# A change to a kernel

A Trainium2 kernel in raw Bass. Each change is traced through the code before it is run; then its result is given, and at the end why.

## The inputs

The reference program's inputs, by name, type and shape:

~~~text
x: float32 [4, 256, 256]
ctx_1024: float32 [4, 256, 128]
g_xattn: float32 [2]
g_ffn: float32 [2]
L0_xattn_Wq: float32 [128, 128]
L0_xattn_bq: float32 [128]
L0_xattn_Wk: float32 [128, 128]
L0_xattn_bk: float32 [128]
L0_ffn_gate_w: float32 [1408, 256]
L0_ffn_down_w: float32 [256, 704]
L0_ffn_gate_norm_w: float32 [256]
L0_ffn_down_norm_w: float32 [704]
L1_xattn_Wq: float32 [256, 2048]
L1_xattn_Wk: float32 [128, 2048]
L1_xattn_Wv: float32 [128, 2048]
L1_xattn_Wo: float32 [2048, 256]
L1_xattn_gq: float32 [128]
L1_xattn_gk: float32 [128]
L1_ffn_gate_w: float32 [64, 256]
L1_ffn_gu_w: float32 [64, 128, 256]
L1_ffn_dp_w: float32 [64, 256, 64]
L1_ffn_sh_gate_w: float32 [64, 256]
L1_ffn_sh_up_w: float32 [64, 256]
L1_ffn_sh_down_w: float32 [256, 64]
L1_ffn_sh_gate1_w: float32 [1, 256]
~~~

## The kernel

This version passes the check below. Parts that the changes do not touch are left out, as marked.

~~~python
from contextlib import ExitStack
import concourse.bass as bass
from concourse import mybir
F32 = mybir.dt.float32
F32R = mybir.dt.float32r
BF16 = mybir.dt.bfloat16
ALU = mybir.AluOpType
ACT = mybir.ActivationFunctionType
AX = mybir.AxisListType
P = 128
BATCH, SEQ, HID, CDIM = 4, 256, 256, 128
TOK = BATCH * SEQ
TILES = TOK // P
KH = HID // P
# ... lines 15 to 22 left out
EPAIRS = EXPERTS // 2
# ... lines 24 to 32 left out
def flamingo_kernel(nc, x_tok, ctx_tok, ctxT, qk0, bias0, gains, gate_wT, down_wT, down_tail,
                    norm_g1, norm_g2, gqk, head_qk, head_vo, router_w, expert_w, shared_w,
                    shared_down, outT, w_rows):
    with ExitStack() as ctx:
# ... lines 37 to 40 left out
        pairs = [ctx.enter_context(nc.psum_tensor(f"bank{2 * i}", [P, 2, 512], F32)) for i in range(4)]
        bank = [pairs[i // 2][:, i % 2, :] for i in range(8)]
# ... lines 43 to 56 left out
        tg = sb("tg", [P, 4])
# ... lines 58 to 112 left out
        l_hvo, l_out = [sem("l_hvo0"), sem("l_hvo1")], sem("l_out")
# ... lines 114 to 160 left out
        PIECES = (slice(0, SEQ), slice(SEQ, 2 * SEQ), slice(2 * SEQ, 4 * SEQ))
# ... lines 162 to 208 left out
        inter_hi, inter_lo = sd("inter_hi", [P, 2, 512], F32R), sd("inter_lo", [P, 2, 512], F32R)
        s_hi, s_lo = sd("s_hi", [P, KH, 2, EI], F32R), sd("s_lo", [P, KH, 2, EI], F32R)
        sdn_hi, sdn_lo = sd("sdn_hi", [P, HID], F32R), sd("sdn_lo", [P, HID], F32R)
        xT_end = sd("xT_end", [P, KH, TOK])
        final = sd("final", [P, 2, 2, 512])
# ... lines 214 to 222 left out
        t_G, t_U, t_SU, t_W, t_D, t_F, a_silu, a_Ihi, a_Ehi, v_mul1, v_mul2, v_Ilo, v_Elo, v_out = (sem(n) for n in (
            "t_G", "t_U", "t_SU", "t_W", "t_D", "t_F", "a_silu", "a_Ihi", "a_Ehi", "v_mul1", "v_mul2", "v_Ilo", "v_Elo",
            "v_out"))
        GB, UB = 6, 7
        ACC = [[0, 4], [1, 5]]
# ... lines 228 to 232 left out
        def bank4(i):
            return bank[i][:, :].rearrange("p (a n) -> p a n", a=2)
# ... lines 235 to 240 left out
        e_hi, e_lo = front_hi, front_lo
# ... lines 242 to 244 left out
        def split_mm(pe, out, l_hi, l_lo, r_hi_, r_lo_, start, stop):
            pe.matmul(out, l_hi, r_hi_, start=start, stop=False, skip_group_check=True)
            pe.matmul(out, l_hi, r_lo_, start=False, stop=False, skip_group_check=True)
            return pe.matmul(out, l_lo, r_hi_, start=False, stop=stop, skip_group_check=True)
        @block.sync
        def _(sp):
# ... lines 251 to 277 left out
            load_qk(2)
            sp.wait_ge(v_Wlo, 2)
            load_qk(3)
            load_vo(3)
            load_vo(4)
            sp.wait_ge(v_Wlo, 3)
            load_qk(4)
            load_vo(5)
            load_vo(6)
            load_vo(7)
            sp.wait_ge(v_Wlo, 4)
            load_qk(5)
            sp.wait_ge(v_Wlo, 5)
            load_qk(6)
            sp.wait_ge(g_Wlo, 1)
            load_qk(PAIRS - 1)
            for q in range(2):
                sp.wait_ge(g_Wlo, 4 + 3 * q)
                sp.dma_start(e_raw(q), expert_w[q]).then_inc(l_exp[q], 16)
            sp.wait_ge(t_M, PAIRS)
            sp.dma_start(e_raw(2), expert_w[2]).then_inc(l_exp[2], 16)
            def spread_rows(r, e, t):
                for h in range(2):
                    row = w_rows[bass.ds(e * 2 + h, 1), t * 512:(t + 1) * 512].rearrange("a n -> (a n)")
                    sp.dma_start(w_all[h * EI:(h + 1) * EI, r, :],
                                 row.partition_broadcast(EI)).then_inc(l_wall[r], 16)
            def keep_rows(half):
                sp.wait_ge(a_wk, half + 1)
                sp.dma_start(w_rows[:, half * 512:(half + 1) * 512], w_keep[0:EXPERTS, half, :]).then_inc(l_wrows, 16)
                sp.wait_ge(l_wrows, half * 16 + 16)
            def load_expert(r, e):
                sp.dma_start(e_raw(r),
                             expert_w[bass.ds(e, 1)].rearrange("a p n -> (a p) n")).then_inc(l_exp[r], 16)
            keep_rows(0)
            sp.wait_ge(t_K, GROUPS)
            for q in range(2):
                spread_rows(q, q, 0)
            sp.wait_ge(t_Y, 2 * (GROUPS - PAIRS + 4))
            load_expert(3, 3)
            for q in range(2, 4):
                spread_rows(q, q, 0)
            def first_half(q, r):
                sp.wait_ge(v_Elo, q - 5)
                load_expert(r, q)
                sp.wait_ge(v_mul2, q - 3)
                spread_rows(r, q, 0)
            for q in range(4, 6):
                sp.wait_ge(g_Elo, q - 3)
                load_expert(q - 4, q)
                sp.wait_ge(v_mul2, q - 3)
                spread_rows(q - 4, q, 0)
            for q in range(6, 24):
                first_half(q, q % 4)
            keep_rows(1)
            def move_x(a, b):
                to = xT_end[32 * (b % 4):32 * (b % 4) + 32, b // 4, :].rearrange("p (t n) -> p t n", t=TILES)
                sp.dma_start(to[:, :, 32 * a:32 * a + 32],
                             x_blocks[32 * a:32 * a + 32, :, 32 * b:32 * b + 32]).then_inc(l_xT, 16)
            for q in range(24, EPAIRS):
                first_half(q, q % 4)
                if q >= EPAIRS - 4:
                    sp.wait_ge(v_xT, 4)
                    move_x(q % 4, 0)
            def second_half(e, r):
                sp.wait_ge(v_Elo, e + (EPAIRS - 5))
                load_expert(r, e)
                sp.wait_ge(v_mul2, e + (EPAIRS - 3 if isinstance(e, int) and e < 4 else EPAIRS - 1))
                spread_rows(r, e, 1)
            for e in range(16):
                second_half(e, e % 4)
                if e < 12:
                    move_x(2 * e % 4, 1 + e // 2)
                    move_x(2 * e % 4 + 1, 1 + e // 2)
                else:
                    move_x(e % 4, 7)
            with sp.Fori(4, EPAIRS // 4 - 1) as i:
                for r in range(4):
                    second_half(i * 4 + r, r)
            for hb in range(2):
                sp.wait_ge(v_out, hb + 1)
# ... lines 358 to 367 stand in the diff
            pool.memset(ident[:, :], 0.0).then_inc(pool_const, 1)
            pool.memset(minus_half[:, :], -0.5).then_inc(pool_const, 1)
            pool.memset(minus_magic[:, :], -MAGIC).then_inc(pool_const, 1)
            pool.wait_ge(pool_const, 4)
            pool.affine_select(out=ident[:, :], in_=ident[:, :], compare_op=ALU.not_equal, fill=1.0, base=0,
                               pattern=[[-1, P]], channel_multiplier=1).then_inc(pool_const, 1)
            def power(asked, k, src, dst, n, done):
                pool.wait_ge(asked, k + 1)
                pool.tensor_tensor(dst, src, minus_half[:, 0:n], ALU.pow).then_inc(done, 1)
            def both_w(p):
                pool.wait_ge(l_hqk[p % 2], (p // 2) * 16 + 16)
                link_g(pool, pool.tensor_scalar(w_hi(p), raw[:, p % 2, :], 1.0, 0.0, ALU.mult, ALU.add))
                pool.tensor_tensor(w_lo(p), raw[:, p % 2, :], f(w_hi(p)), ALU.subtract).then_inc(g_Wlo, 1)
            def low_w(p, piece):
                c = slice(piece * 2 * P, (piece + 1) * 2 * P)
                pool.wait_ge(a_Whi, p)
                pool.tensor_tensor(w_lo(p)[:, c], raw[:, p % 2, c], f(w_hi(p)[:, c]),
                                   ALU.subtract).then_inc(g_Wlo, 1)
            def root_0(b):
                c = slice(2 * b, 2 * b + 2)
                pool.wait_ge(v_pw1, b + 1)
                pool.tensor_scalar(negm[:, c], mv[:, c, 0], -1.0, 0.0, ALU.mult, ALU.add)
                pool.tensor_scalar(vare[:, c], mv[:, c, 1], 1.0, EPS, ALU.mult, ALU.add).then_inc(g_va0, 1)
            def power_0(b):
                c = slice(2 * b, 2 * b + 2)
                pool.wait_ge(g_va0, b + 1)
                pool.tensor_tensor(rstd[:, c], vare[:, c], minus_half[:, 0:2], ALU.pow).then_inc(g_pw1, 1)
            def root_1(b):
                c = slice(2 * b, 2 * b + 2)
                pool.wait_ge(v_pw2, b + 1)
                pool.tensor_scalar(tinyB[:, 0, c], mv[:, c, 1], 1.0 + EPS, EPS * EPS, ALU.mult,
                                   ALU.add).then_inc(g_pw2, 1)
            def power_1(b):
                c = slice(2 * b, 2 * b + 2)
                pool.wait_ge(g_pw2, 2 * b + 1)
                pool.tensor_tensor(tinyB[:, 1, c], tinyB[:, 0, c], minus_half[:, 0:2], ALU.pow).then_inc(g_pw2, 1)
            def root_2(b):
                c = slice(2 * b, 2 * b + 2)
                pool.wait_ge(a_h1, 2 * b + 2)
                pool.tensor_scalar(tinyB[:, 5, c], sumh[:, c], 1.0 / INTER, EPS, ALU.mult, ALU.add).then_inc(g_pw3, 1)
            def power_2(b):
                c = slice(2 * b, 2 * b + 2)
                pool.wait_ge(g_pw3, 2 * b + 1)
                pool.tensor_tensor(tinyB[:, 6, c], tinyB[:, 5, c], minus_half[:, 0:2], ALU.pow).then_inc(g_pw3, 1)
            def root_3(b):
                c = slice(2 * b, 2 * b + 2)
                pool.wait_ge(v_pw1, b + BATCH + 1)
                pool.tensor_scalar(negm[:, c], mv[:, c, 0], -1.0, 0.0, ALU.mult, ALU.add)
                pool.tensor_scalar(vare[:, c], mv[:, c, 1], 1.0, EPS, ALU.mult, ALU.add).then_inc(g_va0, 1)
            def power_3(b):
                c = slice(2 * b, 2 * b + 2)
                pool.wait_ge(g_va0, b + BATCH + 1)
                pool.tensor_tensor(rstd[:, c], vare[:, c], minus_half[:, 0:2], ALU.pow).then_inc(g_pw1, 1)
            def scale_gain(gain, loaded):
                pool.wait_ge(loaded, 16)
                pool.tensor_scalar(gain[:, :], gain[:, :], GAIN, 0.0, ALU.mult, ALU.add).then_inc(g_gain, 1)
            def scale_back_1(b):
                c = slice(2 * b, 2 * b + 2)
                pool.wait_ge(v_sc1, b + 1)
                if b == 0:
                    pool.wait_ge(v_abs, 1)
                    pool.tensor_scalar(wsk[:, 0:1], wsc[:, 0:1], 1.0 / (127.0 * GAIN), 0.0, ALU.mult, ALU.add)
                pool.tensor_tensor(tinyB[:, 8, c], tinyB[:, 3, c], tinyB[:, 1, c], ALU.mult).then_inc(g_sc1, 1)
            def limit_1(b):
                c = slice(2 * b, 2 * b + 2)
                pool.wait_ge(g_sc1, 2 * b + 1)
                pool.tensor_scalar(tinyB[:, 4, c], tinyB[:, 8, c], 127.0, wsk[:, 0:1], ALU.max,
                                   ALU.mult).then_inc(g_sc1, 1)
            def scale_back_2(b):
                c = slice(2 * b, 2 * b + 2)
                pool.wait_ge(v_sc2, 2 * b + 2)
                if b == 0:
                    pool.wait_ge(v_abs, 3)
                    pool.wait_ge(a_tg, 1)
                    pool.tensor_scalar(wsk[:, 1:2], wsc[:, 1:2], 1.0 / (127.0 * GAIN), tg[:, 2:3], ALU.mult, ALU.mult)
                pool.tensor_tensor(tinyB[:, 9, c], amax2[:, c], tinyB[:, 6, c], ALU.mult).then_inc(g_sc2, 1)
            def limit_2(b):
                c = slice(2 * b, 2 * b + 2)
                pool.wait_ge(g_sc2, 2 * b + 1)
                pool.tensor_scalar(tinyB[:, 7, c], tinyB[:, 9, c], 127.0, wsk[:, 1:2], ALU.max,
                                   ALU.mult).then_inc(g_sc2, 1)
            def normalise_0(i):
                pool.wait_ge(g_pw1, i // 2 + 1)
                pool.tensor_scalar(u[:, i, :], x[:, i, :], negm[:, i:i + 1], rstd[:, i:i + 1], ALU.add,
                                   ALU.mult).then_inc(g_u0, 1)
            def normalise_1(i):
                pool.wait_ge(g_pw1, i // 2 + BATCH + 1)
                pool.tensor_scalar(u[:, i, :], x[:, i, :], negm[:, i:i + 1], rstd[:, i:i + 1], ALU.add,
                                   ALU.mult).then_inc(g_u1, 1)
            def round_gate(k):
                pool.wait_ge(v_abs, 2)
                pool.tensor_scalar(gate_raw[:, k, :], gate_raw[:, k, :], wsi[:, 0:1], MAGIC, ALU.mult,
                                   ALU.add).then_inc(g_gr, 1)
# ... lines 461 to 619 left out
            def shared_gate(half):
                pool.wait_ge(a_wexp, 2 * half + 2)
                wait(pool, t_wk, half)
                link_g(pool, pool.tensor_scalar(shg[:, :], shg[:, :], 0.5, 0.5, ALU.mult, ALU.add))
                link_g(pool, pool.tensor_scalar(shcat[:, :, 0].bitcast(F32R), shg[:, :], 1.0, 0.0, ALU.mult, ALU.add))
                pool.tensor_tensor(shcat[:, :, 1].bitcast(F32R), shg[:, :], shcat[:, :, 0],
                                   ALU.subtract).then_inc(g_sg, 1)
            for g in range(AHEAD, GROUPS):
# ... lines 628 to 658 left out
                if g in (27, 29):
                    pool.wait_ge(a_Ehi, q + 1)
                    pool.tensor_tensor(e_lo[:, q, :], e_raw(q), f(e_hi[:, q, :]),
# ... lines 662 to 674 left out
        def _(pe):
# ... lines 676 to 694 left out
            def query_key(i, h, bk):
                c = PIECES[h]
                pe.matmul(bank[bk][:, 0:c.stop - c.start], wqk0[:, i, :], ctxT_raw[:, c],
                          start=True, stop=True).then_inc(t_qkA, 1)
            def warm():
                pe.wait_ge(pool_const, 1)
                for _ in range(9):
                    pe.matmul(bank[4][:, 0:P], ones[:, :], ones[:, :], start=True, stop=True)
# ... lines 703 to 728 left out
            def sum_abs(parts, bk):
                pe.wait_ge(a_abs, parts[-1] + 1)
                for c in parts:
                    mm = pe.matmul(bank[bk][:, 0:1], ones[:, :], absum[:, c:c + 1], start=c == parts[0],
                                   stop=c == parts[-1], skip_group_check=True)
                mm.then_inc(t_abs, 1)
            def turn_q1(i, bk):
                pe.wait_ge(v_r1, i + 1)
                for k in range(KH):
                    mm = pe.transpose(bank[bk][:, k * P:(k + 1) * P], w1[:, i, k * P:(k + 1) * P], ident[:, :])
                mm.then_inc(t_q1, 1)
            def half_up(i, c0, done):
                for c in (c0, c0 + 1):
                    for k in range(KH):
                        mm = pe.matmul(bank[c][:, 0:HALF], qT[:, i % 2, k, :],
# ... lines 744 to 754 left out
            def turn_q2(i, bk):
                pe.wait_ge(v_r2, i + 1)
                for k in range(KI):
                    n = P if k < 5 else TAIL
                    to, c = bk + k // 4, k % 4
                    mm = pe.transpose(bank[to][0:n, c * P:(c + 1) * P], w2[:, i, k * P:k * P + n], ident[:, :])
                mm.then_inc(t_q2, 1)
            def down(i, bk2):
                pe.wait_ge(a_q2, i + 1)
                for k in range(KI):
                    n = P if k < 5 else TAIL
                    mm = pe.matmul(bank[bk2][:, HID:2 * HID], hT[0:n, i % 2, k, :], down_t[0:n, k, :],
                                   start=k == 0, stop=k == KI - 1)
                mm.then_inc(t_y2, 1)
            def project(out, lhs_hi, lhs_lo, c, p, w0, k, last):
                return split_mm(pe, out, lhs_hi[:, c:c + P], lhs_lo[:, c:c + P], w_hi(p)[:, w0:w0 + 256],
# ... lines 771 to 809 left out
            def scores(n):
                pe.wait_ge(v_Qlo, n + 1)
                pe.wait_ge(v_Klo, n + 1)
                for h in range(2):
                    wait(pe, a_exp, n * 4 - 2 + 2 * h)
                    for t in range(2):
                        c = slice(t * P, (t + 1) * P)
                        mm = split_mm(pe, bank4(SBK[h])[:, t, :], qh[:, h, n % 2, c], ql[:, h, n % 2, c],
# ... lines 818 to 832 left out
            def values(g):
# ... lines 834 to 838 left out
                for j in range(2):
                    mm = split_mm(pe, bank4(OBK), ctx_hi[:, 2 * b + j, :], ctx_lo[:, 2 * b + j, :],
                                  attT_hi[:, :, j, :], attT_lo[:, :, j, :], j == 0, j == 1)
                mm.then_inc(t_O, 1)
            def output(g, h):
# ... lines 844 to 849 left out
                for t in range(2):
                    c = slice(t * P, (t + 1) * P)
                    mm = split_mm(pe, bank4(YBK)[:, t, :], o_hi[:, h, c], o_lo[:, h, c],
# ... lines 853 to 855 left out
            def keep_busy(bk, times):
                for _ in range(times):
                    pe.matmul(bank[bk][:, :], ctxT_hi[:, 0:P], ctxT_hi[:, 0:512], start=True, stop=True)
# ... lines 859 to 877 left out
            def turn_weights(half, bk):
                pe.wait_ge(g_sg, 2 + half)
                wait(pe, v_wt, 3 * half)
                for i in range(4):
                    mm = pe.transpose(bank[bk][0:EXPERTS + 2, i * P:(i + 1) * P], chosen_all[:, i, :], ident[:, :])
# ... lines 883 to 889 left out
            def gate_mm(par, t, bk, part, done):
                for k in range(KH):
                    c = part * 256 + k * P
                    mm = split_mm(pe, bank[bk][:, :], e_hi[:, par, c:c + P], e_lo[:, par, c:c + P],
# ... lines 894 to 896 left out
            def experts_down(par, slot, t, s, start=False):
                pe.wait_ge(v_Ilo, s + 1)
                for hb in range(2):
                    c = 512 + hb * P
                    mm = split_mm(pe, bank[ACC[hb][t]][:, :], e_hi[:, par, c:c + P], e_lo[:, par, c:c + P],
                                  inter_hi[:, slot, :], inter_lo[:, slot, :], start, False)
# ... lines 903 to 1164 left out
                if g == 30:
                    pe.wait_ge(v_Klo, GROUPS)
                    gate_mm(0, 0, UB, 1, t_U)
            pe.wait_ge(g_Elo, 2)
            gate(1, 0, 1)
            output(GROUPS - 1, 0)
            output(GROUPS - 1, 1)
            up(1, 0, 1)
            pe.wait_ge(a_exp, 4 * GROUPS)
            experts_down(0, 0, 0, 0, True)
            def step(par, slot, t, s, q):
                pe.wait_ge(v_Elo, q - 1)
                gate(par, t, s)
                up(par, t, s)
            for q in range(2, 24):
                step(q % 4, q % 2, 0, q, q)
                experts_down((q - 1) % 4, (q - 1) % 2, 0, q - 1)
                if q in (8, 11):
                    pe.wait_ge(v_Tlo, 2 * GROUPS)
                    turn_rows_2(2 + q // 11, TBK[q // 11])
                if q == 12:
                    router(1, 0, 2)
                    router(1, 1, 3)
                if q == 20:
                    turn_weights(1, 3)
            with pe.Fori(6, EPAIRS // 4) as i:
                for r in range(4):
                    step(r, r % 2, 0, i * 4 + r, i * 4 + r)
                    experts_down((r - 1) % 4, (r - 1) % 2, 0, i * 4 + r - 1)
            def shared_up(t, bk):
                for k in range(KH):
                    mm = split_mm(pe, bank[bk][:, :], s_hi[:, k, :, :], s_lo[:, k, :, :],
                                  xnT_hi[:, k, t * 512:(t + 1) * 512], xnT_lo[:, k, t * 512:(t + 1) * 512],
                                  k == 0, k == KH - 1)
                mm.then_inc(t_SU, 1)
            def shared_gain(t):
                pe.matmul(bank[2 + t][:, :], ones_r[EXPERTS:EXPERTS + 2, :],
                          shT[EXPERTS:EXPERTS + 2, t * 512:(t + 1) * 512], start=True,
                          stop=True).then_inc(t_W, 1)
            def shared_down_mm(slot, t, s, start):
                pe.wait_ge(v_Ilo, s + 1)
                for hb in range(2):
                    c = slice(hb * P, (hb + 1) * P)
                    pe.matmul(bank[ACC[hb][t]][:, :], sdn_hi[:, c], inter_hi[:, slot, :], start=start, stop=False,
                              skip_group_check=True)
                    mm = pe.matmul(bank[ACC[hb][t]][:, :], sdn_lo[:, c], inter_hi[:, slot, :], start=False,
                                   stop=t == 0, skip_group_check=True)
                    mm.then_inc(t_F, 1)
            pe.wait_ge(a_wk, 3)
            shared_gain(0)
            shared_gain(1)
            pe.wait_ge(g_rw, 6)
            pe.wait_ge(a_silu, EPAIRS)
            shared_up(0, GB)
            pe.wait_ge(v_mul1, EPAIRS)
            shared_up(1, UB)
            experts_down(3, 1, 0, EPAIRS - 1)
            for e in range(4):
                q, s = EPAIRS + e, EPAIRS + 2 + e
                if e == 0:
                    pe.wait_ge(v_mul1, EPAIRS + 1)
                step(e, e % 2, 1, s, q)
                if e == 0:
                    shared_down_mm(0, 0, EPAIRS, False)
                    pe.wait_ge(v_mul2, EPAIRS + 2)
                    shared_down_mm(1, 1, EPAIRS + 1, True)
                else:
                    experts_down(e - 1, (e - 1) % 2, 1, s - 1)
            with pe.Fori(1, EPAIRS // 4 - 1) as i:
                for r in range(4):
                    s = i * 4 + (EPAIRS + 2 + r)
                    step(r, r % 2, 1, s, i * 4 + (EPAIRS + r))
                    experts_down((r - 1) % 4, (r - 1) % 2, 1, s - 1)
            for r in range(3):
                q = 2 * EPAIRS - 4 + r
                step(r, r % 2, 1, q + 2, q)
                experts_down((r - 1) % 4, (r - 1) % 2, 1, q + 1)
            def last_up(cols, bk, part, done):
                for k in range(KH):
                    c = part * 256 + k * P
# ... lines 1245 to 1258 stand in the diff
            pe.wait_ge(v_mul1, 2 * EPAIRS + 1)
            last_up(slice(512, 768), UB, 1, t_U)
            last_up(slice(768, 1024), 2, 0, t_G)
            last_up(slice(768, 1024), 3, 1, t_U)
            experts_down(2, 0, 1, 2 * EPAIRS)
            last_down(0)
            last_down(1)
        @block.scalar
        def _(act):
            def copy_rows(k, j, bk):
                act.wait_ge(t_u, k + 1)
                act.activation(xnT_hi[:, :, j * 256:(j + 1) * 256], bank4(bk), ACT.Copy).then_inc(a_u, 1)
            def copy_rows_0(b, bk):
                act.wait_ge(t_u0, b + 1)
                act.activation(xT[:, :, b * 256:(b + 1) * 256], bank4(bk), ACT.Copy).then_inc(a_x0, 1)
            def copy_qk(i, h, k, bk):
                act.wait_ge(t_qkA, k + 1)
                if k == 0:
                    act.wait_ge(l_small, 32)
                c = PIECES[h]
                act.activation(qkA[:, i, c], bank[bk][:, 0:c.stop - c.start], ACT.Identity,
                               bias=bqk[:, i:i + 1]).then_inc(a_qkA, 1)
            def exp_A(b, bk):
                act.wait_ge(v_mA, b + 1)
                for m in range(2):
                    act.activation(attA[:, b, m, :], bank4(bk)[:, m, :], ACT.Exp, bias=nmA[:, b, m:m + 1],
                                   accum_out=sumA[:, b, m:m + 1]).then_inc(a_eA, 1)
            def copy_att(b, bk):
                act.wait_ge(t_aA, b + 1)
                wait(act, t_oA, b - 1)
                act.activation(attT_A[:, b % 2, :, :], bank4(bk), ACT.Copy).then_inc(a_aA, 1)
            def split_w(p):
                act.wait_ge(l_hqk[p % 2], (p // 2) * 16 + 16)
                act.activation(w_hi(p), raw[:, p % 2, :], ACT.Copy).then_inc(a_Whi, 1)
            def square_k(n, bk):
                act.wait_ge(a_rawK, n + 1)
                for c in range(4):
                    sq = bank[bk][:, c * D:(c + 1) * D]
                    act.activation(sq, sq, ACT.Square,
                                   accum_out=ssq[:, n % 2, 4 + c:5 + c]).then_inc(a_sqK, 1)
            def copy_q1(i, bk):
                act.wait_ge(t_q1, i + 1)
                wait(act, t_z1, i - 1)
                act.activation(qT[:, i % 2, :, :].rearrange("p k n -> p (k n)"), bank[bk][:, 0:HID], ACT.Identity,
                               bias=minus_magic[:, 0:1]).then_inc(a_q1, 1)
            def turn_gate(k):
                act.wait_ge(g_gr, k + 1)
                act.activation(gate_t[:, k, :], gate_raw[:, k, :], ACT.Sign, bias=minus_magic[:, 0:1]).then_inc(a_gw, 1)
            def silu_0(i):
                act.wait_ge(t_y1, i + 1)
                if i == 0:
                    act.wait_ge(a_abs, 3)
                act.wait_ge(g_sc1, i // 2 * 2 + 2)
                wait(act, v_h1, i - 1)
                act.activation(silu_g[:, i % 2, :].rearrange("p (c n) -> p c n", c=2), pairs[0][:, :, 0:HALF],
                               ACT.Silu, scale=tinyB[:, 4, i:i + 1]).then_inc(a_s1, 1)
            def square_h(i):
                act.wait_ge(v_h1, i + 1)
                wait(act, a_h1, i)
                act.activation(junk[:, :], h_raw[:, i % 2, :], ACT.Square, accum_out=sumh[:, i:i + 1]).then_inc(a_h1, 1)
            def copy_q2(i, bk):
                act.wait_ge(t_q2, i + 1)
                wait(act, t_y2, i - 1)
                act.activation(hT[:, i % 2, :, :].rearrange("p k n -> p (k n)"),
                               pairs[bk // 2][:, :, :].rearrange("p a n -> p (a n)")[:, 0:KI * P],
                               ACT.Identity, bias=minus_magic[:, 0:1]).then_inc(a_q2, 1)
            def raw_q(n, bk=QBK):
                act.wait_ge(t_Q, n + 1)
                wait(act, t_TQ, n - 1)
                act.activation(q_raw[:, n % 2, :, :, :].rearrange("p t h d -> p (t h d)"), bank[bk][:, :],
                               ACT.Copy).then_inc(a_rawQ, 1)
            def square_q(n, bk=QBK):
                act.wait_ge(a_rawQ, n + 1)
                wait(act, v_mq, n - 1)
                for c in range(4):
                    sq = bank[bk][:, c * D:(c + 1) * D]
                    act.activation(sq, sq, ACT.Square,
                                   accum_out=ssq[:, n % 2, c:c + 1]).then_inc(a_sqQ, 1)
            def raw_k(n, bk=KBK):
                act.wait_ge(t_K, n + 1)
                wait(act, t_TK, n - 1)
                act.activation(k_raw[:, n % 2, :, :, :].rearrange("p t h d -> p (t h d)"), bank[bk][:, :],
# ... lines 1341 to 1371 left out
            def high_m(p, bk=KBK):
# ... lines 1373 to 1377 left out
                act.activation(m_hi[:, p, :, :], bank4(bk), ACT.Copy, scale=tg[:, 1:2]).then_inc(a_Mhi, 1)
            def whole_m(p, bk):
                act.wait_ge(t_M, p + 1)
                act.activation(m_raw[:, p, :, :], bank4(bk), ACT.Copy, scale=tg[:, 1:2]).then_inc(a_Mhi, 1)
# ... lines 1382 to 1385 left out
            def keep_rows(half, bk):
                act.wait_ge(t_wk, half + 1)
                act.activation(w_keep[0:EXPERTS + 2, half, :], bank[bk][0:EXPERTS + 2, :], ACT.Copy).then_inc(a_wk, 1)
# ... lines 1389 to 1392 left out
            def split_e(q):
                act.wait_ge(l_exp[q % 4], (q // 4) * 16 + 16)
                act.activation(e_hi[:, q % 4, :], e_raw(q % 4), ACT.Copy).then_inc(a_Ehi, 1)
            def silu(slot, s, q):
                act.wait_ge(t_G, q + 1)
                wait(act, v_mul1, s - 1)
                act.activation(gate_s[:, slot, :], bank[GB][:, :], ACT.Silu).then_inc(a_silu, 1)
            def high_inter(slot, s):
                act.wait_ge(v_mul2, s + 1)
                act.activation(inter_hi[:, slot, :], inter[:, slot, :], ACT.Copy).then_inc(a_Ihi, 1)
            def silu_shared(slot, s, t, bk):
                act.wait_ge(t_SU, t + 1)
                act.wait_ge(v_mul1, s - 1)
                act.activation(gate_s[EI:P, slot, :], bank[bk][0:EI, :], ACT.Silu).then_inc(a_silu, 1)
            def high_shared(slot, s):
                act.wait_ge(v_mul2, s + 1)
                act.activation(inter_hi[EI:P, slot, :], inter[EI:P, slot, :], ACT.Copy).then_inc(a_Ihi, 1)
# ... lines 1410 to 1412 left out
            def gates():
                act.wait_ge(l_small, 32)
                act.activation(tg[:, :], gains_raw[:, :], ACT.Tanh).then_inc(a_tg, 1)
# ... lines 1416 to 1433 left out
            def load_table(function):
                act.activation(spare[:, :], tg[:, 0:1], function)
# ... lines 1436 to 1647 left out
            def step(r, slot, s, q, expert_turn):
# ... lines 1649 to 1652 left out
                act.activation(e_hi[:, (r + 2) % 4, :], e_raw((r + 2) % 4), ACT.Copy).then_inc(a_Ehi, 1)
# ... lines 1654 to 1657 left out
            for q in range(2, 24):
                if q == 17:
                    silu(1, q, q)
                    weight_exps(1)
                    act.activation(spare[:, :], tg[:, 0:1], ACT.Silu)
# ... lines 1663 to 1682 left out
            for e in range(4):
                q, s = EPAIRS + e, EPAIRS + 2 + e
                silu(e % 2, s, q)
                if e < 2:
                    act.wait_ge(t_F, 2 * e + 2)
# ... lines 1688 to 1701 left out
            def last_silu(half, bk, s):
                cols = slice(half * 256, (half + 1) * 256)
                act.wait_ge(t_G, 2 * EPAIRS + half)
                act.wait_ge(v_mul1, 2 * EPAIRS)
                act.activation(gate_s[:, 1, cols], bank[bk][:, 0:256], ACT.Silu).then_inc(a_silu, 1)
            def last_high(half, s):
                cols = slice(half * 256, (half + 1) * 256)
                act.wait_ge(v_mul2, s + 1)
                act.activation(inter_hi[:, 1, cols], inter[:, 1, cols], ACT.Copy).then_inc(a_Ihi, 1)
# ... lines 1711 to 1716 left out
        def _(dve):
# ... lines 1718 to 1733 left out
            def ask_rstd(i0, i1, asked):
                dve.tensor_scalar(vare[:, i0:i1], mv[:, i0:i1, 1], EPS, None, ALU.add).then_inc(asked, 1)
# ... lines 1736 to 1739 left out
            def low_rows(k, j, bk):
                dve.wait_ge(a_u, k + 1)
                c = slice(j * 256, (j + 1) * 256)
# ... lines 1743 to 1762 left out
            def add_A(b, bk):
# ... lines 1764 to 1767 left out
                dve.scalar_tensor_tensor(xb, bank4(bk), tg[:, 0:1], xb, ALU.mult, ALU.add).then_inc(v_xA, 1)
# ... lines 1769 to 1780 left out
            def absmax_1(b):
                c = slice(2 * b, 2 * b + 2)
                dve.wait_ge(v_tg, 2 * b + 2)
                dve.tensor_reduce(T[:, 3, c], w1[:, c, :], AX.X, ALU.max, apply_absolute_value=True).then_inc(v_am, 1)
            def inv_max_1(b):
                c = slice(2 * b, 2 * b + 2)
                dve.wait_ge(v_am, 2 * b + 1)
                dve.reciprocal(T[:, 10, c], T[:, 3, c]).then_inc(v_am, 1)
            def scales_1(b):
                c = slice(2 * b, 2 * b + 2)
# ... lines 1791 to 1794 left out
            def round_1(i):
                dve.wait_ge(v_sc1, i // 2 + 1)
                dve.tensor_scalar(w1[:, i, :], w1[:, i, :], T[:, 2, i:i + 1], MAGIC, ALU.mult,
                                  ALU.add).then_inc(v_r1, 1)
            def weight_scale(i, bk, n):
                dve.wait_ge(t_abs, i + 1)
                dve.tensor_scalar(wsc[:, i:i + 1], bank[bk][:, 0:1], 1.0 / n, EPS, ALU.mult,
# ... lines 1802 to 1805 left out
            def round_down():
                dve.wait_ge(v_abs, 4)
                dve.tensor_scalar(down_raw[:, :, :], down_raw[:, :, :], wsi[:, 1:2], MAGIC, ALU.mult,
                                  ALU.add).then_inc(v_dr, 1)
# ... lines 1810 to 1825 left out
            def inv_max_2(b):
                c = slice(2 * b, 2 * b + 2)
                dve.wait_ge(v_amax, 2 * b + 2)
                dve.reciprocal(T[:, 11, c], amax2[:, c]).then_inc(v_sc2, 1)
            def scales_2(b):
                c = slice(2 * b, 2 * b + 2)
# ... lines 1832 to 1835 left out
            def round_2(i):
                dve.wait_ge(v_sc2, i // 2 * 2 + 2)
                dve.tensor_scalar(w2[:, i, :], w2[:, i, :], sc2[:, i:i + 1], MAGIC, ALU.mult,
                                  ALU.add).then_inc(v_r2, 1)
            def add_down(i, bk2):
                dve.wait_ge(t_y2, i + 1)
                dve.wait_ge(g_sc2, i // 2 * 2 + 2)
                dve.scalar_tensor_tensor(x[:, i, :], bank[bk2][:, HID:2 * HID], T[:, 7, i:i + 1], x[:, i, :],
                                         ALU.mult, ALU.add).then_inc(v_xB, 1)
# ... lines 1845 to 1852 left out
            def first_mean_k(n):
                dve.wait_ge(a_sqK, n * 4 + 4)
                wait(dve, g_rk, n)
                dve.tensor_scalar(msq[:, 4:8], ssq[:, n % 2, 4:8], 1.0 / D, EPS, ALU.mult, ALU.add).then_inc(v_mk, 1)
# ... lines 1857 to 1864 left out
            def mean_k(n):
# ... lines 1866 to 1868 left out
                for c in range(4):
                    k = k_raw[:, n % 2, c // 2, c % 2, :]
                    dve.tensor_tensor_reduce(out=k_sq[:, c // 2, c % 2, :], in0=k, in1=k, scale=1.0, scalar=0.0,
                                             op0=ALU.mult, op1=ALU.add,
# ... lines 1873 to 1875 left out
                dve.tensor_scalar(msq[:, 4:8], ssq[:, n % 2, 4:8], 1.0 / D, EPS, ALU.mult, ALU.add).then_inc(v_mk, 1)
            def mean_q(n):
                dve.wait_ge(a_sqQ, n * 4 + 4)
                wait(dve, g_rq, n)
                dve.tensor_scalar(msq[:, 0:4], ssq[:, n % 2, 0:4], 1.0 / D, EPS, ALU.mult, ALU.add).then_inc(v_mq, 1)
# ... lines 1881 to 1897 left out
            def add_output(b):
                dve.wait_ge(t_Y, 16 * b + 16)
                xb = x[:, 2 * b:2 * b + 2, :]
                dve.tensor_tensor(xb, bank4(YBK), xb, ALU.add).then_inc(v_Y, 1)
# ... lines 1902 to 1904 left out
            def low_m(p, bk=KBK):
                dve.wait_ge(a_Mhi, p + 1)
                dve.scalar_tensor_tensor(m_lo[:, p, :, :], bank4(bk), tg[:, 1:2], f(m_hi[:, p, :, :]), ALU.mult,
                                         ALU.subtract).then_inc(v_Mlo, 1)
            def take_logits(half, j, bk):
# ... lines 1910 to 1913 left out
                dve.tensor_tensor(logits[:, 2 * j:2 * j + 2, :], bank4(bk)[:, :, LOGC:2 * LOGC],
                                  logits[:, 2 * j:2 * j + 2, :], ALU.add).then_inc(v_log, 1)
# ... lines 1916 to 1931 left out
            def sum_weights(half):
                dve.wait_ge(a_wexp, 2 * half + 2)
                link(dve, dve.tensor_tensor(chosen[:, :, :], chosen[:, :, :], wexp[:, :, :], ALU.mult))
                link(dve, dve.tensor_reduce(wsum[:, :], chosen[:, :, :], AX.X, ALU.add))
# ... lines 1936 to 1940 left out
            def low_e(q):
                dve.wait_ge(a_Ehi, q + 1)
                dve.tensor_tensor(e_lo[:, q % 4, :], e_raw(q % 4), f(e_hi[:, q % 4, :]),
                                  ALU.subtract).then_inc(v_Elo, 1)
            def split_m(p):
                dve.wait_ge(a_Mhi, p + 1)
                link(dve, dve.tensor_scalar(m_hi[:, p, :, :], m_raw[:, p, :, :], 1.0, 0.0, ALU.mult, ALU.add))
                dve.tensor_tensor(m_lo[:, p, :, :], m_raw[:, p, :, :], f(m_hi[:, p, :, :]),
                                  ALU.subtract).then_inc(v_Mlo, 1)
            def times_up(slot, s, q):
                dve.wait_ge(a_silu, s + 1)
                dve.wait_ge(t_U, q + 1)
                dve.tensor_tensor(prod[:, slot, :], gate_s[:, slot, :], bank[UB][:, :],
                                  ALU.mult).then_inc(v_mul1, 1)
            def shared_times_up(slot, s, bk):
                dve.wait_ge(a_silu, s + 1)
                dve.tensor_tensor(prod[EI:P, slot, :], gate_s[EI:P, slot, :], bank[bk][EI:P, :],
                                  ALU.mult).then_inc(v_mul1, 1)
            def times_shared(slot, s, t):
# ... lines 1960 to 1962 left out
                dve.tensor_tensor(inter[EI:P, slot, :], prod[EI:P, slot, :], bank[2 + t][EI:P, :],
                                  ALU.mult).then_inc(v_mul2, 1)
            def low_shared(slot, s):
                dve.wait_ge(a_Ihi, s + 1)
                dve.tensor_tensor(inter_hi[0:EI, slot, :], inter[EI:P, slot, :], f(inter_hi[EI:P, slot, :]),
                                  ALU.subtract).then_inc(v_Ilo, 1)
# ... lines 1969 to 1973 left out
            def low_inter(slot, s):
                dve.wait_ge(a_Ihi, s + 1)
                dve.tensor_tensor(inter_lo[:, slot, :], inter[:, slot, :], f(inter_hi[:, slot, :]),
                                  ALU.subtract).then_inc(v_Ilo, 1)
# ... lines 1978 to 2271 left out
            def low_parts(r, slot, s, expert):
                low_inter(slot, s)
                dve.wait_ge(a_Ehi, expert + 1)
                dve.tensor_tensor(e_lo[:, (r + 2) % 4, :], e_raw((r + 2) % 4), f(e_hi[:, (r + 2) % 4, :]),
# ... lines 2276 to 2283 left out
            def finish(t):
                for hb in range(2):
                    dve.wait_ge(t_F, 4 * t + hb + 1)
                    dve.scalar_tensor_tensor(final[:, hb, t, :], bank[ACC[hb][t]][:, :], tg[:, 3:4],
                                             xT_end[:, hb, t * 512:(t + 1) * 512], ALU.mult, ALU.add).then_inc(v_out, 1)
            for q in range(2, 24):
                products(q, q % 2, q, q, q // 4)
                if q in (2, 3, 4, 5):
                    link(dve, tile_stats(q + 2, q + 3))
                if q == 5:
                    ask_rstd(4, TILES, v_pw1)
                if q == 6:
                    dve.wait_ge(g_pw1, 2 * BATCH + 3)
                if q in (6, 7, 9, 10):
                    normalise(q - 2 - q // 9, q - 1 - q // 9)
                if q == 14:
                    best_eight(1)
                if q == 15:
                    shift_logits()
                if q == 16:
                    choose()
                if q == 18:
                    sum_weights(1)
                if q == 19:
                    weights()
                if q in (20, 21, 22, 23):
                    t = slice(2 * (q - 20), 2 * (q - 20) + 2)
                    dve.transpose(x_blocks[:, t, :], x[:, t, :]).then_inc(v_xT, 1)
                low_parts(q, q % 2, q, q + 2)
                if q in (8, 11):
                    low_rows(6 + q // 11, 2 + q // 11, TBK[q // 11])
                if q in (12, 13):
                    take_logits(1, q - 12, q - 10)
            with dve.Fori(6, EPAIRS // 4) as i:
                for r in range(4):
                    step(r, r % 2, i * 4 + r, i * 4 + r, i * 4 + (r + 2), i)
            shared_times_up(0, EPAIRS, GB)
            times_shared(0, EPAIRS, 0)
            shared_times_up(1, EPAIRS + 1, UB)
            low_shared(0, EPAIRS)
            times_shared(1, EPAIRS + 1, 1)
            low_shared(1, EPAIRS + 1)
            for e in range(4):
                q, s = EPAIRS + e, EPAIRS + 2 + e
                step(e, e % 2, s, q, q + 2, q // 4)
            with dve.Fori(1, 5) as i:
                for r in range(4):
                    step(r, r % 2, i * 4 + (EPAIRS + 2 + r), i * 4 + (EPAIRS + r), i * 4 + (EPAIRS + r + 2),
                         i + EPAIRS // 4)
            dve.wait_ge(l_xT, 32 * 16)
            finish(0)
            with dve.Fori(5, EPAIRS // 4 - 1) as i:
                for r in range(4):
                    step(r, r % 2, i * 4 + (EPAIRS + 2 + r), i * 4 + (EPAIRS + r), i * 4 + (EPAIRS + r + 2),
                         i + EPAIRS // 4)
            for r in range(3):
                q = 2 * EPAIRS - 4 + r
                if r < 2:
                    step(r, r % 2, q + 2, q, q + 2, q // 4)
                else:
                    last_steps(r, r % 2, q + 2, q, q // 4)
            def last_loaded(half, s):
                cols = slice(half * 256, (half + 1) * 256)
                dve.wait_ge(a_silu, s + 1)
                dve.wait_ge(l_wall[3], EPAIRS // 2 * 32)
                dve.tensor_tensor(prod[:, 1, cols], gate_s[:, 1, cols], w_all[:, 3, cols], ALU.mult).then_inc(v_mul1, 1)
            def last_up(half, bk, s):
                cols = slice(half * 256, (half + 1) * 256)
                dve.wait_ge(v_mul1, s + 1)
                dve.wait_ge(t_U, 2 * EPAIRS + half)
                dve.wait_ge(a_Ihi, 2 * EPAIRS)
                dve.tensor_tensor(inter[:, 1, cols], prod[:, 1, cols], bank[bk][:, 0:256], ALU.mult).then_inc(v_mul2, 1)
            def last_low(half, s):
                cols = slice(half * 256, (half + 1) * 256)
                dve.wait_ge(a_Ihi, s + 1)
                dve.tensor_tensor(inter_lo[:, 1, cols], inter[:, 1, cols], f(inter_hi[:, 1, cols]),
                                  ALU.subtract).then_inc(v_Ilo, 1)
            last_loaded(0, 2 * EPAIRS + 1)
            last_up(0, UB, 2 * EPAIRS + 1)
            last_loaded(1, 2 * EPAIRS + 2)
# ... lines 2364 to 2370 stand in the diff
    from concourse.bass_utils import run_bass_kernel_spmd
    a = {k: np.asarray(v) for k, v in inputs.items()}
    def tiles(v):
        return v.reshape(TILES, P, v.shape[-1]).transpose(1, 0, 2)
    def parts(v):
        return v.reshape(-1, P, v.shape[-1]).transpose(1, 0, 2)
    ctx2 = a["ctx_1024"].reshape(TOK, CDIM)
    wq = a["L1_xattn_Wq"].reshape(KH, P, PAIRS, 2, D).transpose(2, 1, 0, 3, 4).reshape(PAIRS, P, 512)
    wk = a["L1_xattn_Wk"].reshape(P, PAIRS, 2 * D).transpose(1, 0, 2)
    wv = a["L1_xattn_Wv"].reshape(CDIM, PAIRS, 2, D).transpose(1, 3, 2, 0).reshape(PAIRS, D, 2 * CDIM)
    wo = a["L1_xattn_Wo"].reshape(PAIRS, 2, D, HID).transpose(0, 2, 1, 3).reshape(PAIRS, D, 2 * HID)
    gu = a["L1_ffn_gu_w"].reshape(EPAIRS, 2, 2, EI, KH, P).transpose(0, 5, 2, 4, 1, 3).reshape(EPAIRS, P, 512)
    dp = a["L1_ffn_dp_w"].reshape(EPAIRS, 2, HID, EI).transpose(0, 1, 3, 2).reshape(EPAIRS, P, HID)
    router = np.concatenate([a["L1_ffn_gate_w"], a["L1_ffn_sh_gate1_w"],
                             np.zeros((1, HID), np.float32)], 0).T
    downT = a["L0_ffn_down_w"].T
    arrays = {
        "x_tok": tiles(a["x"].reshape(TOK, HID)),
        "ctx_tok": tiles(ctx2),
        "ctxT": ctx2.T,
        "qk0": np.stack([a["L0_xattn_Wq"].T, a["L0_xattn_Wk"].T], 1),
        "bias0": np.stack([a["L0_xattn_bq"], a["L0_xattn_bk"]], 1),
        "gains": np.broadcast_to(np.concatenate([a["g_xattn"], a["g_ffn"]])[None, :], (P, 4)),
        "gate_wT": parts(a["L0_ffn_gate_w"].T),
        "down_wT": parts(downT[:5 * P]),
        "down_tail": downT[5 * P:],
        "norm_g1": a["L0_ffn_gate_norm_w"],
        "norm_g2": a["L0_ffn_down_norm_w"],
        "gqk": np.stack([a["L1_xattn_gq"], a["L1_xattn_gk"]], 1),
        "head_qk": np.concatenate([wq, wk], 2),
        "head_vo": np.concatenate([wv, wo], 2),
        "router_w": parts(router),
        "expert_w": np.concatenate([gu, dp], 2),
        "shared_w": np.stack([parts(a["L1_ffn_sh_gate_w"].T), parts(a["L1_ffn_sh_up_w"].T)], 1),
        "shared_down": a["L1_ffn_sh_down_w"].T,
    }
    arrays = {k: np.ascontiguousarray(v) for k, v in arrays.items()}
    nc = bacc.Bacc("TRN2", target_bir_lowering=False, num_devices=1)
    aps = [nc.dram_tensor(f"in_{k}", v.shape, mybir.dt.from_np(v.dtype), kind="ExternalInput").ap()
           for k, v in arrays.items()]
    out = nc.dram_tensor("outT", (KH, P, TOK), F32, kind="ExternalOutput").ap()
    w_rows = nc.dram_tensor("w_rows", (EXPERTS, TOK), F32, kind="Internal").ap()
    flamingo_kernel(nc, *aps, out, w_rows)
    r = run_bass_kernel_spmd(nc, [{f"in_{k}": v for k, v in arrays.items()}], core_ids=[0])
    outT = r.results[0]["outT"]
    return np.ascontiguousarray(outT.reshape(HID, TOK).T).reshape(BATCH, SEQ, HID)
~~~

## The check

Each version is built for the chip and then run in the instruction-level simulator with its race detector on. The run must end, and the outputs must be finite and agree with the reference within bounds. A version can fail by a data race, a semaphore race, a deadlock, NaN or inf, wrong values, a read of memory that it has not written, or a refusal by the build. The simulator fills memory that was never written with NaN and refuses most reads of bytes that still belong to an earlier tile.

## Change 1, to the kernel above

~~~diff
--- before.py
+++ after.py
@@ -358,10 +358,12 @@
                 sp.dma_start(outT[hb, :, 0:512], final[:, hb, 0, :]).then_inc(l_out, 16)
             for e in range(EPAIRS - 4, EPAIRS):
                 second_half(e, e % 4)
-            for hb in range(2):
-                sp.wait_ge(v_out, 2 + hb + 1)
-                sp.dma_start(outT[hb, :, 512:1024], final[:, hb, 1, :]).then_inc(l_out, 16)
-            sp.wait_ge(l_out, 64)
+            for half in range(2):
+                for hb in range(2):
+                    sp.wait_ge(v_out, 2 + 2 * half + hb + 1)
+                    sp.dma_start(outT[hb, :, 512 + half * 256:768 + half * 256],
+                                 final[:, hb, 1, half * 256:(half + 1) * 256]).then_inc(l_out, 16)
+            sp.wait_ge(l_out, 96)
         @block.gpsimd
         def _(pool):
             pool.memset(ones[:, :], 1.0).then_inc(pool_const, 1)
@@ -1245,14 +1247,13 @@
                     mm = split_mm(pe, bank[bk][:, 0:256], e_hi[:, 3, c:c + P], e_lo[:, 3, c:c + P],
                                   xnT_hi[:, k, cols], xnT_lo[:, k, cols], k == 0, k == KH - 1)
                 mm.then_inc(done, 1)
-            def last_down(hb):
-                c = 512 + hb * P
-                for half in range(2):
-                    cols = slice(half * 256, (half + 1) * 256)
-                    pe.wait_ge(v_Ilo, 2 * EPAIRS + 2 + half)
-                    mm = split_mm(pe, bank[ACC[hb][1]][:, cols], e_hi[:, 3, c:c + P], e_lo[:, 3, c:c + P],
-                                  inter_hi[:, 1, cols], inter_lo[:, 1, cols], False, half == 1)
-                mm.then_inc(t_F, 1)
+            def last_down(half):
+                cols = slice(half * 256, (half + 1) * 256)
+                pe.wait_ge(v_Ilo, 2 * EPAIRS + 2 + half)
+                for hb in range(2):
+                    c = 512 + hb * P
+                    split_mm(pe, bank[ACC[hb][1]][:, cols], e_hi[:, 3, c:c + P], e_lo[:, 3, c:c + P],
+                             inter_hi[:, 1, cols], inter_lo[:, 1, cols], False, True).then_inc(t_F, 1)
             pe.wait_ge(v_Elo, 2 * EPAIRS - 2)
             pe.wait_ge(a_silu, 2 * EPAIRS + 1)
             last_up(slice(512, 768), GB, 0, t_G)
@@ -2364,7 +2365,13 @@
             last_up(1, 3, 2 * EPAIRS + 2)
             last_low(0, 2 * EPAIRS + 1)
             last_low(1, 2 * EPAIRS + 2)
-            finish(1)
+            for half in range(2):
+                cols = slice(half * 256, (half + 1) * 256)
+                for hb in range(2):
+                    dve.wait_ge(t_F, 4 + 2 * half + hb + 1)
+                    dve.scalar_tensor_tensor(final[:, hb, 1, cols], bank[ACC[hb][1]][:, cols], tg[:, 3:4],
+                                             xT_end[:, hb, 512 + half * 256:768 + half * 256],
+                                             ALU.mult, ALU.add).then_inc(v_out, 1)
 def kernel(**inputs):
     import numpy as np
     import concourse.bacc as bacc
~~~

### Trace

1. The hunks.
- Hunk 1 (SP): the two stores of `final[:, hb, 1, :]` become four stores of 256 columns, waiting on `v_out` 3..6. The last wait on `l_out` goes from 64 to 96.
- Hunk 2 (PE): `last_down` swaps its loops, with `half` outside and `hb` inside. It touches banks `ACC[0][1]` = 4 and `ACC[1][1]` = 5, waits on `v_Ilo`, and increments `t_F` four times where it did twice. `stop` is now True each time.
- Hunk 3 (DVE): `finish(1)` becomes four `scalar_tensor_tensor` of 256 columns. They read banks 4 and 5, `tg` and `xT_end`, write `final`, wait on `t_F` and increment `v_out`.

2. The count of `t_F`. `shared_down_mm` has `mm.then_inc(t_F, 1)` inside its `hb` loop and is called twice, so `t_F` reaches 4 before the tail. The old `finish(1)` waited for `4 * t + hb + 1` = 5 and 6, which matches two old increments after those four. The new increments, in PE program order:
- `last_down(0)`, hb 0: bank 4, columns 0:256, `t_F` = 5.
- `last_down(0)`, hb 1: bank 5, columns 0:256, `t_F` = 6.
- `last_down(1)`, hb 0: bank 4, columns 256:512, `t_F` = 7.
- `last_down(1)`, hb 1: bank 5, columns 256:512, `t_F` = 8.

The DVE waits `4 + 2 * half + hb + 1` give 5, 6, 7, 8 for (0,0), (0,1), (1,0), (1,1). Each value names the group that writes the columns then read. `split_mm` returns its third matmul, so the increment sits on the last write of the group. The Trainium skill, "TensorE: Matmul & The Clock Gate", states that matmuls start and end in program order, so each value has one meaning.

3. The waits on `v_Ilo`. The values are `2 * EPAIRS + 2 + half` as before. `last_low(0, ...)` and `last_low(1, ...)` write `inter_lo[:, 1, cols]` and supply those two increments. `last_down(0)` reads only columns 0:256 of `inter_hi` and `inter_lo`, behind the first wait, and `last_down(1)` reads 256:512 behind the second. `inter_hi` is covered through `dve.wait_ge(a_Ihi, s + 1)` in `last_low`. Both reads follow their writers.

4. Can the new order deadlock? The DVE program runs `last_low(0)`, `last_low(1)`, and then the four new instructions. Both `v_Ilo` increments are issued before the first `t_F` wait, so the PE reaches 8 without any of the new DVE instructions. SP waits on `v_out`, which depends only on `t_F`. No cycle forms.

5. The count of `v_out` and `l_out`. `finish(0)` gives `v_out` 1 and 2, and the new instructions give 3, 4, 5, 6. SP waits `2 + 2 * half + hb + 1` = 3, 4, 5, 6 and stores `final[:, hb, 1, half*256:(half+1)*256]`, the slice that the instruction with that increment wrote. The destination columns are 512:768 and 768:1024 per `hb`, disjoint and together equal to the old 512:1024. Two earlier stores and four new ones at 16 each give 96, so `sp.wait_ge(l_out, 96)` is the full count.

6. Accumulation. All twelve matmuls have `start=False`, as the old ones had. Banks 4 and 5 were opened by `shared_down_mm(1, 1, EPAIRS + 1, True)` over all 512 columns, so the bits are set and each column range receives its three additions once. The changed `stop` marks a last matmul only. The Trainium skill, "PSUM — Partial Sum Buffer", says that this flag has no observable effect on hardware. Every call carries `skip_group_check=True`. The sums are unchanged.

7. Operands of the new DVE instructions. Each has one PSUM tensor input, one SBUF tensor input `xT_end` and the SBUF pointer scalar `tg[:, 3:4]`, all from partition 0 over 128 partitions, with 256 fp32 columns on each side. `xT_end` was written by `move_x` and is covered by the earlier `dve.wait_ge(l_xT, 32 * 16)`. The `xT_end` columns 512 + half*256 onward match the bank columns for t = 1. The four outputs are disjoint, and none of the four reads what another writes. The neighbour in front, `last_low(1)`, writes `inter_lo`, which they do not read.

8. Does the DVE read bank 4 while the PE still writes it? In the old code `last_down(0)` finished both halves of bank 4 before `t_F` became 5, and `last_down(1)` wrote only bank 5. The read of bank 4 therefore ran beside writes to another bank.

In the new code the first DVE instruction waits for `t_F` >= 5 only and reads `bank[4][:, 0:256]` on all 128 partitions. After that increment the PE issues three matmuls into bank 5, then `pe.wait_ge(v_Ilo, 2 * EPAIRS + 3)`, then three matmuls into `bank[4][:, 256:512]`.

What does that wait order? It is met by `last_low(1)`, which stands before the DVE read in program order, so it does not put the PE writes after the read. The PE has no wait on `v_out` in `last_down`. The DVE wait for 5 does not put the read after those writes either, since they complete at 7. The read of bank 4 and the writes of `last_down(1)` into bank 4 have no order in either direction.

9. Do disjoint columns save it? The same PSUM page states that a TensorE write and a VectorE read on one bank and quadrant collide whether they touch the same bytes or disjoint columns, that the chip raises `PSUM_COLLISION`, and that the reader mostly gets wrong data. Its rule is to guard by bank, not by address. `bank[4]` is `pairs[2][:, 0, :]`, 512 fp32 = 2 KiB, one bank, and both halves lie in it on all four quadrants.

10. How likely is the overlap in time? Both sides are released by nearly the same event. The DVE read of bank 4 starts once `last_low(1)` is through, and the completion of `last_low(1)` is what frees the PE to write bank 4, columns 256:512. The two streams thus start close together. Bank 5 repeats the pattern: the read at `t_F` >= 6 of columns 0:256 is unordered with the writes of group (1,1), which complete at 8. The reads at 7 and 8 come after the last write to their banks and are safe.

11. Weighing. The semaphore counts, the store slices, the operands and the accumulation all close in steps 2 to 7, and step 4 finds no cycle. The one fault is the missing order between the DVE read of bank 4, columns 0:256, and the PE writes to bank 4, columns 256:512, with the same fault on bank 5 next. The lack of order holds on every schedule. A detector that compared bytes alone would let it through, but the check counts a PSUM bank conflict as a data race. The forecast is a failure by a bank conflict on bank 4 at the first new `scalar_tensor_tensor`.

Verdict before the run: it fails with a data race (chance of passing: 14 in 100).

### Result

The version failed with a data race.

~~~text
PsumBankConflict: PSUM bank conflict (core 0): DVE READ(bank4) and the earlier PE WRITE(bank4) both use PSUM bank 4, partitions 0-31, and nothing orders them: the earlier instruction is PE instruction #3583 and engine DVE is only synchronized with PE instructions through #3577.
Prior Instruction I-5306 :  PE Matmult out=[dt.float32@bank4_set+256:[[1024, 128], [1, 256]]] in=[dt.float32r@inter_hi_set+768:[[1024, 128], [1, 256]], dt.float32r@front_lo_set+2816:[[3840, 128], [1, 128]]] start_tensor_calc=False stop_tensor_calc=True tile_size=(128, 128) tile_position=(0, 0)  update:S[t_F]++1
Current Instruction I-9276 : DVE TensorScalarPtr wait:S[t_F]>=5 out=[dt.float32@final_set+512:[[2048, 128], [1, 256]]] in=[dt.float32@bank4_set:[[1024, 128], [1, 256]], dt.float32@tg_set+3:[[4, 128], [1, 1]], dt.float32@xT_end_set+512:[[2048, 128], [1, 256]]] op0=AluOpType.mult reverse0=False op1=AluOpType.add reverse1=False apply_transpose=False is_tensor_scalar_addr=False is_scalar_tensor_tensor=True is_tensor_tensor_scan=False negate_second_output=False  update:S[v_out]++1
~~~

## Trying a fix

Steps 8 to 10 found it: the `t_F`>=5 read of `bank4` meets PE #3583, last matmul of `last_down(1)` on columns 256:512, while DVE knows PE only through #3577. The PE must wait for `v_out` 3 before bank 4 and, likewise, 4 before bank 5.

~~~diff
--- before.py
+++ after.py
@@ -1253,4 +1253,6 @@
                 for hb in range(2):
                     c = 512 + hb * P
+                    if half == 1:
+                        pe.wait_ge(v_out, 2 + hb + 1)
                     split_mm(pe, bank[ACC[hb][1]][:, cols], e_hi[:, 3, c:c + P], e_lo[:, 3, c:c + P],
                              inter_hi[:, 1, cols], inter_lo[:, 1, cols], False, True).then_inc(t_F, 1)
~~~

`v_out` 3 and 4 come from the half-0 reads of banks 4 and 5, so each second-half write follows the read of its bank. Those reads need only `t_F` 5 and 6, issued before the new waits, so no cycle forms. Later `v_out` increments follow the counted ones in DVE order. The remaining risk is a fault hidden behind the first, in the stores or the reopened accumulation; it looks small. Chance of passing: 92 in 100.

The patched version passed the check.

The pass confirms that the waits order both banks; the patched version was not run on a chip. The patch cures the fault: the four stores stay split, but a second-half write no longer runs beside the first-half read of its bank. The cause's "last matmul of `last_down(1)`" is false: #3583 is the last into bank 4, and three into bank 5 follow. The wait for `v_out` 4 was not tested alone.

## Why change 1 failed

The Trainium skill, "PSUM — Partial Sum Buffer", gives the rule: two engines on one bank and quadrant must be ordered, even on disjoint columns. Before the change, one `mm.then_inc(t_F, 1)` after both halves put each read by `finish(1)` behind every write to its bank. On a chip, where the accesses overlap, the page reports status 1004 and mostly wrong data for the reader.

The trace in hindsight. The forecast was right. Step 8 decided it, with the bank rule of step 9, and the message bears out step 11: for two engines' accesses to PSUM, the check compares bank and quadrant, not bytes.

The second fault, of step 10, on bank 5, was not reported; the patched version orders it by the same line. Step 4 says that the PE reaches 8 without any of the new DVE instructions. That holds for the change but not for the patched version, where the PE waits for two of them, still without a cycle. Its "depends only on `t_F`", like "need only" in the reasoning for the patch, leaves out that the new reads also stand behind `last_low(1)` in DVE order; that adds no cycle, because `last_low(1)` and what stands before it on the DVE wait for no second-half matmul of `last_down`.

Steps 2 and 3 rested in part on left-out lines for the totals of `t_F` and `v_Ilo`, and "start close together" in step 10 was a guess about timing. The patched version keeps the changed `stop` and the counts up to `t_F` 8, `v_out` 6 and `l_out` 96, and its pass bears out step 5 and, in the simulator, the unchanged sums of step 6.

To carry over. When the evacuation of a PSUM accumulator is split into column ranges to start earlier, list for each read every matmul that writes the same bank and quadrant, and check that a wait puts it before or after that read. Disjoint columns of one bank and quadrant do not separate the accesses of two engines.
